# A change to a kernel

A Trainium2 kernel in raw Bass. Each change is traced through the code before it is run; then its result is given, and at the end why.

## The inputs

From the reference program:

~~~python
kernel_name = 'mk_decoder_postln_d1_seqx_r4_4ad5f7'
~~~

The reference program's inputs, by name, type and shape:

~~~text
x: float32 [16, 256, 256]
ctx_1024: float32 [16, 77, 256]
mask_BxSxS2_if1: int32 [16, 256, 77]
L0_attn_Wq: float32 [256, 1024]
L0_attn_Wk: float32 [256, 1024]
L0_attn_Wv: float32 [256, 1024]
L0_attn_Wo: float32 [1024, 256]
L0_attn_Wa: float32 [256, 16]
L0_attn_ba: float32 [16]
L0_xattn_Wq: float32 [256, 256]
L0_xattn_bq: float32 [256]
L0_xattn_Wk: float32 [256, 256]
L0_xattn_bk: float32 [256]
L0_xattn_Wv: float32 [256, 256]
L0_xattn_bv: float32 [256]
L0_xattn_Wo: float32 [256, 256]
L0_xattn_bo: float32 [256]
L0_ffn_router_w: float32 [8, 256]
L0_ffn_gate_w: float32 [8, 256, 512]
L0_ffn_gate_b: float32 [8, 512]
L0_ffn_up_w: float32 [8, 256, 512]
L0_ffn_up_b: float32 [8, 512]
L0_ffn_down_w: float32 [8, 512, 256]
L0_ffn_down_b: float32 [8, 256]
~~~

## The kernel

This version passes the check below. Parts that the changes do not touch are left out, as marked.

~~~python
from contextlib import ExitStack
import concourse.bass as bass
from concourse import mybir
F32 = mybir.dt.float32
F32R = mybir.dt.float32r
BF16 = mybir.dt.bfloat16
I32 = mybir.dt.int32
U32 = mybir.dt.uint32
ALU = mybir.AluOpType
ACT = mybir.ActivationFunctionType
# ... lines 11 to 16 stand in the diff
        self.B, self.N, self.D = x.shape
        self.NB = self.N // P
# ... lines 19 to 23 left out
        self.E, _, self.FF = gate_w.shape
    def semaphore(self, nc, name):
        self.counted.append(nc.alloc_semaphore(name))
# ... lines 27 to 30 left out
        self.counted = []
class CrossInputs:
    def __init__(self, nc, sh, ctx, ctx_in, mask, wq, bq, wk, bk, wv, bv, wo, bo, router_w):
        D, KC, NB, S2, E = sh.D, sh.KC, sh.NB, sh.S2, sh.E
        ROWS = sh.B * S2
# ... lines 36 to 38 left out
        def sb(name, shape, dt=F32):
            return ctx.enter_context(nc.sbuf_tensor(name, shape, dt))
        self.ident = sb("ident", [P, P])
# ... lines 42 to 46 left out
        self.loaded, self.mask_loaded = nc.alloc_semaphore("b_loaded"), nc.alloc_semaphore("b_mask_loaded")
        self.N_LOADS = 3 + KC * KC + 1 + 2 + 2 + 2
        self.KC, self.D, self.ROWS = KC, D, ROWS
    def load(self, sp):
        ctx_in, mask, wq, bq, wk, bk, wv, bv, wo, bo, router_w = self.sources
        KC, D, FULL, LEFT, loaded = self.KC, self.D, self.FULL, self.LEFT, self.loaded
# ... lines 53 to 61 left out
        for col, b_in in ((self.bq_col, bq), (self.bk_col, bk)):
            sp.dma_start(col[:], b_in.rearrange("(k p) -> p k", p=P), allow_slow_non_contiguous=True).then_inc(loaded, 16)
        for rows, b_in in ((self.bv_rows, bv), (self.bo_rows, bo)):
# ... lines 65 to 69 left out
def linear_attention(nc, sh, cross, x, wq, wk, wv, wo, wa, ba, x1_dram, x1_bo_dram):
    B, N, D, H, DH, NB, KC, PAIRS = sh.B, sh.N, sh.D, sh.H, sh.DH, sh.NB, sh.KC, sh.PAIRS
# ... lines 72 to 78 left out
    with ExitStack() as ctx:
        def sb(name, shape, dt=F32):
            return ctx.enter_context(nc.sbuf_tensor(name, shape, dt))
        def ps(name, shape, dt=F32):
            return ctx.enter_context(nc.psum_tensor(name, shape, dt))
        def sem(name):
            return sh.semaphore(nc, name)
# ... lines 86 to 92 left out
        ident, ident_bf = cross.ident, sb("a_ident_bf", [P, P], BF16)
        ones, upto = sb("a_ones", [P, P]), sb("a_upto", [P, P])
        pick_head = sb("a_pick_head", [CP, H, P], BF16)
        x_in, x_res = sb("a_x_in", [P, NB, D]), sb("a_x_res", [P, NB, D])
# ... lines 97 to 111 left out
        resid = sb("a_resid", [P, NB, D])
        stats, mv = sb("a_stats", [P, NB, 6]), sb("a_mv", [P, NB, 2])
        ln_var, rstd = sb("a_ln_var", [P, NB]), sb("a_rstd", [P, NB])
        eps_col, den_eps = sb("a_eps_col", [P, 1]), sb("a_den_eps", [P, 1])
# ... lines 116 to 132 left out
        pool_turns, vec_turns, pe_turns = sem("a_pool_turns"), sem("a_vec_turns"), sem("a_pe_turns")
# ... lines 134 to 144 left out
        keys_summed, o_made, ln_done, rden_done = (
            sem("a_keys_summed"), sem("a_o_made"), sem("a_ln_done"), sem("a_rden_done"))
        oT_done, oT_hi_done, oT_lo_done, y_added = (
            sem("a_oT_done"), sem("a_oT_hi_done"), sem("a_oT_lo_done"), sem("a_y_added"))
        resid_done, ln_step, var_ready, rstd_step, x1_ready, x1_bo_ready = (
            sem("a_resid_done"), sem("a_ln_step"), sem("a_var_ready"), sem("a_rstd_step"), sem("a_x1_ready"), sem("a_x1_bo_ready"))
        block = ctx.enter_context(nc.Block())
# ... lines 152 to 157 left out
        def has(b, ahead):
            return not isinstance(b, int) or 0 <= b + ahead < B
# ... lines 160 to 312 left out
            def root(b):
                act.wait_ge(var_ready, b + 1)
                act.activation(ln_var[:], mv[:, :, 1], ACT.Ln, bias=eps_col[:]).then_inc(rstd_step, 1)
                act.wait_ge(rstd_step, 2 * b + 1)
                act.activation(rstd[:], ln_var[:], ACT.Exp, scale=-0.5).then_inc(rstd_step, 1)
# ... lines 318 to 405 left out
            def normalise(b, g):
                n = b * PAIRS + g
                vec.wait_ge(rden_done, n + 1)
                if exists(b, g, 2):
                    vec.wait_ge(oT_lo_done, n - 1)
                vec.tensor_tensor(oT[g % 2][:], ps_o[g % 2][:, 0, :], rden[g % 2][:], ALU.mult).then_inc(oT_done, 1)
# ... lines 412 to 477 left out
        def _(pe):
# ... lines 479 to 622 left out
# ... lines 623 to 629 stand in the diff
    CB = -(-ROWS // P)
    SEQS = 4
    KCOLS = SEQS * S2
    PAD = 80
    HH = H // 2
    TILES = P // 32
    HT = HH // TILES
    SLOTS = KC * HT
    CHUNKS = H * PAD // P
    GROUPS = ((0, 4), (4, 8), (8, CHUNKS))
# ... lines 640 to 643 left out
    with ExitStack() as ctx:
        def sb(name, shape, dt=F32):
            return ctx.enter_context(nc.sbuf_tensor(name, shape, dt))
        def ps(name, shape, dt=F32):
            return ctx.enter_context(nc.psum_tensor(name, shape, dt))
        def sem(name):
            return sh.semaphore(nc, name)
        ident, pair_mask = cross.ident, sb("b_pair_mask", [P, HT])
# ... lines 652 to 657 left out
        eps_col = sb("b_eps_col", [P, 1])
# ... lines 659 to 662 left out
        x_in, x_bo = sb("b_x_in", [P, NB, D]), sb("b_x_bo", [P, NB, D])
# ... lines 664 to 671 left out
        resid = sb("b_resid", [P, NB, D])
        stats, mv = sb("b_stats", [P, NB, 6]), sb("b_mv", [P, NB, 2])
# ... lines 674 to 679 stand in the diff
        ps_m = ps("b_ps_m", [P, 2, N])
# ... lines 681 to 686 stand in the diff
# ... lines 687 to 690 left out
        x2_stored, vec_turns = sem("b_x2_stored"), sem("b_vec_turns")
        pool_turns = sem("b_pool_turns")
# ... lines 693 to 697 left out
        y_made, y_kept = sem("b_y_made"), sem("b_y_kept")
        ln_step, var_ready, rstd_step, x2_ready = sem("b_ln_step"), sem("b_var_ready"), sem("b_rstd_step"), sem("b_x2_ready")
        x2T_made, x2T_kept, lg_made, lg_kept = sem("b_x2T_made"), sem("b_x2T_kept"), sem("b_lg_made"), sem("b_lg_kept")
# ... lines 701 to 707 stand in the diff
# ... lines 708 to 717 left out
        def has(b, ahead):
            return not isinstance(b, int) or 0 <= b + ahead < B
# ... lines 720 to 728 left out
        def _(sp):
# ... lines 730 to 743 left out
            def load_v(b, par):
                if has(b, -2):
                    sp.wait_ge(o_made, b - 1)
                for h, k0, k1, row, slot in value_pieces():
                    col = h % (HH // 2) * DK
                    sp.dma_start(v_now[par][row:row + k1 - k0, :, slot, col:col + DK],
                                 v_seqs[b][k0:k1, :, h // 2 % 2, h // SLOTS, h % 2, :])\
# ... lines 751 to 758 stand in the diff
# ... lines 759 to 779 left out
# ... lines 780 to 788 stand in the diff
            pool.affine_select(out=first_half[:], in_=first_half[:], compare_op=ALU.is_ge, fill=0.0, base=0,
                               pattern=[[-32, TILES]], channel_multiplier=1).then_inc(consts_step, 1)
            pool.wait_ge(consts_step, 3)
            pool.affine_select(out=first_half[:], in_=first_half[:], compare_op=ALU.is_ge, fill=0.0, base=DK - 1,
                               pattern=[[32, TILES]], channel_multiplier=-1).then_inc(consts_step, 1)
# ... lines 794 to 869 left out
            def normalise(b):
                act.wait_ge(var_ready, b + 1)
                act.activation(ln_var[:], mv[:, :, 1], ACT.Ln, bias=eps_col[:]).then_inc(rstd_step, 1)
                act.wait_ge(rstd_step, 4 * b + 1)
                act.activation(rstd[:], ln_var[:], ACT.Exp, scale=-0.5).then_inc(rstd_step, 1)
                act.wait_ge(rstd_step, 4 * b + 2)
                act.activation(minus_rstd[:], rstd[:], ACT.Copy, scale=-1.0).then_inc(rstd_step, 1)
                act.wait_ge(rstd_step, 4 * b + 3)
                for blk in range(NB):
                    ins = act.activation(shift[:, blk:blk + 1], mv[:, blk, 0:1], ACT.Copy, scale=minus_rstd[:, blk:blk + 1])
                ins.then_inc(rstd_step, 1)
                act.wait_ge(rstd_step, 4 * b + 4)
                if has(b, -1):
                    act.wait_ge(x2_stored, 32 * b)
                    act.wait_ge(x2T_made, b)
                for blk in range(NB):
                    ins = act.activation(x2[:, blk, :], resid[:, blk, :], ACT.Identity, bias=shift[:, blk:blk + 1],
                                         scale=rstd[:, blk:blk + 1])
                ins.then_inc(x2_ready, 1)
# ... lines 889 to 980 left out
            def statistics(b):
                vec.wait_ge(y_kept, b + 1)
                for blk in range(NB):
                    vec.bn_stats(stats[:, blk, :], resid[:, blk, :]).then_inc(ln_step, 1)
                vec.wait_ge(ln_step, NB * b + NB)
                vec.sem_inc(vec_turns, 1)
                for blk in range(NB):
                    ins = vec.bn_aggr(mv[:, blk, :], stats[:, blk, :])
                ins.then_inc(var_ready, 1)
# ... lines 990 to 1179 left out
class Plan:
    def __init__(self, sh):
        self.T, self.HALF = 512, 256
        self.SHIFT = self.T.bit_length() - 1
        self.TOKENS = sh.B * sh.N
        self.BLOCKS = self.TOKENS // P
        self.BIGS = 2 * self.TOKENS // self.T
        self.HALVES = self.halves_needed(sh.E)
        self.TILES = self.BIGS + self.HALVES
        self.ROWS = self.BIGS * self.T + self.HALVES * self.HALF
        self.COLS = self.ROWS // P
# ... lines 1191 to 1193 left out
        for spare in range(self.BIGS + 1):
# ... lines 1195 to 1201 left out
    def blocks(self, t):
        return (self.T if not isinstance(t, int) or t < self.BIGS else self.HALF) // P
    def first_block(self, t):
        if not isinstance(t, int) or t <= self.BIGS:
            return t * (self.T // P)
        return (self.BIGS * self.T + (t - self.BIGS) * self.HALF) // P
    def blocks_of_parity(self, t, turn):
# ... lines 1209 to 1215 stand in the diff
        def sb(name, shape, dt=F32):
            return ctx.enter_context(nc.sbuf_tensor(name, shape, dt))
        def sem(name):
            return sh.semaphore(nc, name)
        shifted, probs, rest = sb("r_shifted", [P, NBK, E]), sb("r_probs", [P, NBK, E]), sb("r_rest", [P, NBK, E])
        same, key = sb("r_same", [P, NBK, E]), sb("r_key", [P, NBK, E])
# ... lines 1222 to 1224 left out
        col, rcol = sb("r_col", [P, NBK]), sb("r_rcol", [P, NBK])
        order = sb("r_order", [P, E])
# ... lines 1227 to 1229 left out
        before, ones = sb("r_before", [P, P]), sb("r_ones", [P, P])
        sums = [sb(f"r_sums{k}", [P, NBK, E]) for k in range(2)]
        in_block, rank = sb("r_in_block", [P, NBK, E]), sb("r_rank", [P, NBK, E])
        slot_f, slot_i = sb("r_slot_f", [P, NBK]), sb("r_slot_i", [P, NBK], I32)
        full_i, extra, some = sb("r_full_i", [P, E], I32), sb("r_extra", [P, E]), sb("r_some", [P, E])
        kinds = [sb(f"r_kinds{k}", [P, 3, E]) for k in range(2)]
# ... lines 1236 to 1248 stand in the diff
            pool.iota(tile_no_i[:, 0:BIGS], pattern=[[1, BIGS]], base=0, channel_multiplier=0).then_inc(consts_step, 1)
            pool.iota(tile_no_i[:, BIGS:TILES], pattern=[[1, TILES - BIGS]], base=0, channel_multiplier=0).then_inc(consts_step, 1)
            pool.memset(ones[:], 1.0).then_inc(consts_step, 1)
            pool.wait_ge(consts_step, 4)
            pool.affine_select(out=before[:], in_=ones[:], compare_op=ALU.is_gt, fill=0.0, base=0,
                               pattern=[[1, P]], channel_multiplier=-1).then_inc(consts_ready, 1)
        @block.scalar
        def _(act):
            act.wait_ge(shifted_done, 1)
            act.activation(probs[:], shifted[:], ACT.Exp).then_inc(exp_done, 1)
        @block.tensor
        def _(pe):
            pe.wait_ge(picks_ready, 1)
            pe.wait_ge(consts_ready, 1)
            flat = both[:].rearrange("p n e -> p (n e)")
            pe.matmul(ps_rank[:, 0, :], before[:], flat, start=True, stop=True)
            pe.matmul(ps_rank[:, 1, :], ones[:], flat, start=True, stop=True).then_inc(ranked, 1)
        @block.vector
        def _(vec):
            steps = [0]
            def link(ins):
                steps[0] += 1
                ins.then_inc(step, 1)
                vec.wait_ge(step, steps[0])
# ... lines 1273 to 1285 left out
            for k, left in ((0, probs), (1, rest)):
                link(vec.tensor_reduce(top[k][:], left[:], AX.X, ALU.max))
                link(vec.tensor_tensor(same[:], left[:], over(top[k][:]), ALU.is_equal))
                link(vec.tensor_tensor(key[:], same[:], each_block(order[:]), ALU.mult))
# ... lines 1290 to 1295 stand in the diff
            vec.wait_ge(picks_ready, 1)
            link(vec.tensor_scalar(tot[:], tot[:], 1e-9, None, ALU.add))
# ... lines 1298 to 1303 stand in the diff
            a, b = sums
# ... lines 1305 to 1355 left out
            link(vec.tensor_tensor(rank[:], rank[:], each_block(shift[:]), ALU.add))
            link(vec.tensor_tensor(rank[:], rank[:], in_big[:], ALU.add))
# ... lines 1358 to 1365 stand in the diff
                link(vec.scalar_tensor_tensor(slot_row[k][:], slot_col[k][:], -float(P), slot_f[:], ALU.mult, ALU.add))
            for n, tiles in enumerate((slice(0, BIGS), slice(BIGS, TILES))):
                link(vec.tensor_scalar(expert_of[:, tiles], tile_no[:, tiles], a[:, n, 0:1], None, ALU.is_ge))
                for e in range(1, E - 1):
# ... lines 1370 to 1376 stand in the diff
    TB, FC = T // P, FF // P
    NBK, COLS = plan.BLOCKS, plan.COLS
    HOT = 8
    BATCHES = 2 * NBK // HOT
    with ExitStack() as ctx:
        def sb(name, shape, dt=F32):
            return ctx.enter_context(nc.sbuf_tensor(name, shape, dt))
        def ps(name, shape, dt=F32):
            return ctx.enter_context(nc.psum_tensor(name, shape, dt))
        def sem(name):
            return sh.semaphore(nc, name)
        def sems(name):
            return [sem(f"{name}{n}") for n in range(2)]
# ... lines 1390 to 1393 left out
        gu_hi, gu_lo = ([sb(f"e_gu_{x}{n}", [P, KC, 2 * FF], F32R) for n in range(2)] for x in ("hi", "lo"))
# ... lines 1395 to 1401 stand in the diff
        col_hot = [sb(f"e_col_hot{n}", [P, HOT, COLS], F32R) for n in range(2)]
        token = sb("e_token", [P, COLS])
# ... lines 1404 to 1408 left out
        y_out = [sb(f"e_y_out{n}", [P, TB, D]) for n in range(2)]
        ps_x = [ps(f"e_ps_x{k}", [P, T]) for k in range(KC)]
        ps_g, ps_u, ps_y = ([ps(f"e_ps_{x}{n}", [P, 512]) for n in range(2)] for x in "guy")
        rows_loaded, table_turned, table_ready = sem("e_rows_loaded"), sem("e_table_turned"), sem("e_table_ready")
        where_loaded, sp_turns, pool_turns = sem("e_where_loaded"), sem("e_sp_turns"), sem("e_pool_turns")
        vec_turns = sem("e_vec_turns")
        gu_loaded, dn_loaded, b_loaded = sems("e_gu_loaded"), sems("e_dn_loaded"), sems("e_b_loaded")
        x_loaded, y_stored = sems("e_x_loaded"), sems("e_y_stored")
        counts_ready, count_step = sem("e_counts_ready"), sem("e_count_step")
        hot_ready, hot_used, token_kept, index_ready = (
            sem("e_hot_ready"), sem("e_hot_used"), sem("e_token_kept"), sems("e_index_ready"))
        gu_hi_done, gu_lo_done, dn_hi_done, dn_lo_done = (
            sems("e_gu_hi_done"), sems("e_gu_lo_done"), sems("e_dn_hi_done"), sems("e_dn_lo_done"))
# ... lines 1422 to 1428 stand in the diff
            for t in range(2):
# ... lines 1430 to 1435 left out
        def has(t, ahead):
            return not isinstance(t, int) or 0 <= t + ahead < TILES
        def rounds(t):
            return first_block(t) // 2 if isinstance(t, int) else t * (TB // 2)
        @block.sync
        def _(sp):
# ... lines 1442 to 1449 left out
            def load_gate_up(e, par):
                for n, w in enumerate((gate_w, up_w)):
                    sp.dma_start(gu_raw[par][:, :, n * FF:(n + 1) * FF],
                                 w[bass.ds(e, 1)].rearrange("a (k p) f -> p (a k) f", p=P)).then_inc(gu_loaded[par], 16)
# ... lines 1454 to 1469 stand in the diff
                    sp.wait_ge(gu_lo_done[par], turn + 1)
                    load_gate_up(e, par)
                    sp.wait_ge(dn_lo_done[par], turn + 1)
# ... lines 1473 to 1497 stand in the diff
                for blk in range(blocks(t)):
                    pool.indirect_dma_start(x_in[par][:, blk, :], None, x2_dram,
                                            bass.IndirectOffsetOnAxis(index[par][:, blk:blk + 1], 0))\
                        .then_inc(x_loaded[par], 16)
            def low_parts(par, turn):
                pool.wait_ge(gu_hi_done[par], turn + 1)
                pool.sem_inc(pool_turns, 1)
                for k in range(KC):
                    for cols in (slice(0, FF), slice(FF, 2 * FF)):
# ... lines 1507 to 1521 stand in the diff
                act.wait_ge(gu_loaded[par], 16 * GU_LOADS * (turn + 1))
# ... lines 1523 to 1536 left out
            def tile(t, par, turn):
                rows = blocks(t) * P
                def gates(f):
# ... lines 1540 to 1542 left out
                    act.activation(gate[n][:, 0:rows], ps_g[n][:, 0:rows], ACT.Silu, bias=bias[par][:, 0, f:f + 1]).then_inc(gate_done[n], 1)
                def hid_high(f):
                    n, m = f % 2, t * (FC // 2) + f // 2
# ... lines 1546 to 1558 stand in the diff
                for f in range(2, FC):
# ... lines 1560 to 1563 left out
            gu_high(0, 0, 0)
# ... lines 1565 to 1570 stand in the diff
                vec.wait_ge(x_hi, t + 1)
                rows = blocks(t) * P
                for k in range(KC):
                    ins = vec.tensor_tensor(xT_lo[par][:, k, 0:rows], ps_x[k][:, 0:rows], xT_hi[par][:, k, 0:rows].bitcast(F32),
# ... lines 1575 to 1581 stand in the diff
                    vec.tensor_tensor(y_out[par][:, blk, :], ps_y[n][:, 0:D], dn_bias[par][:], ALU.add).then_inc(y_kept[n], 1)
            def dn_low(par, turn):
                vec.wait_ge(dn_hi_done[par], turn + 1)
# ... lines 1585 to 1593 stand in the diff
                def hidden(f):
# ... lines 1595 to 1610 left out
                if has(t, 2):
# ... lines 1612 to 1626 stand in the diff
                    vec.wait_ge(hot_used, i - 1)
                vec.tensor_tensor(row_hot[i % 2][:], count[:].unsqueeze(1).to_broadcast([P, HOT, P]),
                                  slot_row[k][:, first:first + HOT].unsqueeze(2).to_broadcast([P, HOT, P]), ALU.is_equal)
                for j in range(HOT):
                    n = first + j
                    ins = vec.tensor_scalar(col_hot[i % 2][:, j, :], count[:, 0:COLS], slot_col[k][:, n:n + 1],
# ... lines 1633 to 1643 stand in the diff
        @block.tensor
        def _(pe):
            pe.wait_ge(rows_loaded, 32)
            pe.transpose(ps_y[0][:, 0:2 * E * FC], bias_rows[:], ident[0:2 * E * FC, 0:2 * E * FC]).then_inc(table_turned, 1)
# ... lines 1648 to 1693 left out
# ... lines 1694 to 1796 stand in the diff
        sh = Shapes(x, Wq, ctx_1024, gate_w)
# ... lines 1798 to 1822 stand in the diff
def kernel(**inputs):
# ... lines 1824 to 1828 left out
    for name in _INS:
        a = _np.ascontiguousarray(inputs[name])
        arrays[f"in_{name}"] = a
        args.append(nc.dram_tensor(f"in_{name}", a.shape, mybir.dt.from_np(a.dtype), kind="ExternalInput").ap())
# ... lines 1833 to 1835 left out
~~~

## The check

Each version is built for the chip and then run in the instruction-level simulator with its race detector on. The run must end, and the outputs must be finite and agree with the reference within bounds. A version can fail by a data race, a semaphore race, a deadlock, NaN or inf, wrong values, a read of memory that it has not written, or a refusal by the build. The simulator fills memory that was never written with NaN and refuses most reads of bytes that still belong to an earlier tile.

## Change 1, to the kernel above

~~~diff
--- before.py
+++ after.py
@@ -11,6 +11,7 @@
 AX = mybir.AxisListType
 P = 128
 LN_EPS = 1e-5
+META = 4
 class Shapes:
     def __init__(self, x, wq, ctx, gate_w):
         self.counted = []
@@ -623,7 +624,7 @@
             add_y(B - 1, PAIRS - 3)
             add_y(B - 1, PAIRS - 2)
             add_y(B - 1, PAIRS - 1)
-def cross_attention(nc, sh, cross, x1_dram, x1_bo_dram, mask, x2_dram, x2_all, logits_all):
+def cross_attention(nc, sh, cross, x1_dram, x1_bo_dram, mask, x2_dram, sum_dram, logits_all):
     B, N, D, H, NB, KC, S2, E = sh.B, sh.N, sh.D, sh.H, sh.NB, sh.KC, sh.S2, sh.E
     DK = D // H
     ROWS = B * S2
@@ -674,6 +675,7 @@
         ln_var, rstd = sb("b_ln_var", [P, NB]), sb("b_rstd", [P, NB])
         minus_rstd, shift = sb("b_minus_rstd", [P, NB]), sb("b_shift", [P, NB])
         x2, x2T = sb("b_x2", [P, NB, D]), sb("b_x2T", [P, KC, N])
+        spare = sb("b_spare", [P, D + META])
         v_dram = nc.dram_tensor("b_v_scratch", [ROWS, D], F32).ap()
         ps_s = ps("b_ps_s", [P, TILES, 512])
         ps_t = ps("b_ps_t", [P, 2, 512])
@@ -681,6 +683,7 @@
         ps_o = ps("b_ps_o", [P, 2, N])
         ps_lg = ps_m[:, 0, 0:NB * E].rearrange("p (n e) -> p n e", n=NB)
         loaded, mask_loaded = cross.loaded, cross.mask_loaded
+        spare_ready, spare_stored = sem("b_spare_ready"), sem("b_spare_stored")
         consts_step, consts_ready = sem("b_consts_step"), sem("b_consts_ready")
         w_turned, w_kept = sem("b_w_turned"), sem("b_w_kept")
         cT_made, cT_kept, kk_made, kk_kept, vv_made, vv_kept = (
@@ -701,7 +704,8 @@
         block = ctx.enter_context(nc.Block())
         x1_rows = x1_dram.rearrange("b (k p) d -> b p k d", p=P)
         x1_bo_rows = x1_bo_dram.rearrange("b (k p) d -> b p k d", p=P)
-        x2_rows = x2_dram.rearrange("b (k p) d -> b p k d", p=P)
+        x2_rows = x2_dram[0:B * N, 0:D].rearrange("(b k p) d -> b p k d", b=B, p=P)
+        sum_rows = sum_dram[0:B * N, :].rearrange("(b k p) d -> b p k d", b=B, p=P)
         mask_rows = mask.rearrange("b (k p) s -> b p k s", p=P)
         v_seqs = v_dram.rearrange("(b s) (t c r j d) -> b s c t r j d", s=S2, t=KC, c=2, r=2, j=HT)
         FULL, LEFT, N_LOADS = cross.FULL, cross.LEFT, cross.N_LOADS
@@ -751,8 +755,11 @@
                         .then_inc(v_loaded[par], 16)
             def store_x2(b):
                 sp.wait_ge(x2_ready, b + 1)
-                sp.dma_start(x2_all[:, bass.ts(b, NB), :], x2[:]).then_inc(x2_stored, 16)
+                sp.dma_start(sum_rows[b], x2[:]).then_inc(x2_stored, 16)
                 sp.dma_start(x2_rows[b], x2[:]).then_inc(x2_stored, 16)
+            sp.wait_ge(spare_ready, 1)
+            sp.dma_start(x2_dram[B * N:B * N + P, :], spare[:]).then_inc(spare_stored, 16)
+            sp.dma_start(sum_dram[B * N:B * N + P, :], spare[:, 0:D]).then_inc(spare_stored, 16)
             sp.dma_start(x_in[:], x1_rows[0]).then_inc(x_in_loaded, 16)
             sp.dma_start(x_bo[:], x1_bo_rows[0]).then_inc(x_bo_loaded, 16)
             sp.wait_ge(kk_kept, KC)
@@ -780,9 +787,11 @@
             all_sequences(sp, sequence)
             store_x2(B - 2)
             store_x2(B - 1)
+            sp.wait_ge(spare_stored, 32)
             sp.wait_ge(x2_stored, 32 * B)
         @block.gpsimd
         def _(pool):
+            pool.memset(spare[:], 0.0).then_inc(spare_ready, 1)
             pool.memset(first_half[:], 1.0).then_inc(consts_step, 1)
             pool.memset(eps_col[:], LN_EPS).then_inc(consts_step, 1)
             pool.wait_ge(consts_step, 2)
@@ -1209,7 +1218,7 @@
         if not isinstance(t, int) or t < self.BIGS:
             return self.T // P * (turn + 1)
         return (self.BIGS // 2 * self.T + (turn + 1 - self.BIGS // 2) * self.HALF) // P
-def route_tokens(nc, sh, plan, logits, slots, slot_col, slot_row, gates, tile_table):
+def route_tokens(nc, sh, plan, logits, slot_col, slot_row, x2_dram, expert_of, tile_table):
     E, D = sh.E, sh.D
     NBK, T, HALF, BIGS, TILES = plan.BLOCKS, plan.T, plan.HALF, plan.BIGS, plan.TILES
     with ExitStack() as ctx:
@@ -1236,13 +1245,19 @@
         base, fits, used = sb("r_base", [P, 2]), sb("r_fits", [P, 2, E]), sb("r_used", [P, 2, E])
         ends = [sb(f"r_ends{k}", [P, 2, E]) for k in range(2)]
         firsts, limit, shift = sb("r_firsts", [P, 2, E]), sb("r_limit", [P, E]), sb("r_shift", [P, E])
-        expert_of = sb("r_expert_of", [P, TILES])
+        gates = [sb(f"r_gates{k}", [P, NBK]) for k in range(2)]
+        meta = sb("r_meta", [P, NBK, META])
         ps_rank = ctx.enter_context(nc.psum_tensor("r_ps_rank", [P, 2, NBK * E], F32))
         consts_step, consts_ready, step = sem("r_consts_step"), sem("r_consts_ready"), sem("r_step")
         shifted_done, exp_done, picks_ready, ranked = (
             sem("r_shifted_done"), sem("r_exp_done"), sem("r_picks_ready"), sem("r_ranked"))
-        slots_ready = sem("r_slots_ready")
+        meta_ready, meta_stored = sem("r_meta_ready"), sem("r_meta_stored")
         block = ctx.enter_context(nc.Block())
+        @block.sync
+        def _(sp):
+            sp.wait_ge(meta_ready, 1)
+            sp.dma_start(x2_dram[0:plan.TOKENS, D:D + META].rearrange("(n p) m -> p n m", p=P), meta[:]).then_inc(meta_stored, 16)
+            sp.wait_ge(meta_stored, 16)
         @block.gpsimd
         def _(pool):
             pool.iota(order_i[:], pattern=[[-1, E]], base=E, channel_multiplier=0).then_inc(consts_step, 1)
@@ -1290,6 +1305,7 @@
                 link(vec.tensor_reduce(col[:], key[:], AX.X, ALU.max))
                 link(vec.tensor_tensor(picked[k][:], key[:], over(col[:]), ALU.is_equal))
                 if k == 0:
+                    link(vec.tensor_scalar(meta[:, :, 2], col[:], -1.0, float(E), ALU.mult, ALU.add))
                     link(vec.scalar_tensor_tensor(rest[:], picked[0][:], -2.0, probs[:], ALU.mult, ALU.add))
             link(vec.tensor_tensor(both[:], picked[0][:], picked[1][:], ALU.add))
             vec.tensor_tensor(tot[:], top[0][:], top[1][:], ALU.add).then_inc(picks_ready, 1)
@@ -1298,6 +1314,9 @@
             link(vec.reciprocal(rcol[:], tot[:]))
             for k in range(2):
                 link(vec.tensor_tensor(gates[k][:], top[k][:], rcol[:], ALU.mult))
+            link(vec.tensor_tensor(meta[:, :, 0], gates[0][:], gates[1][:], ALU.subtract))
+            link(vec.tensor_copy(meta[:, :, 3], gates[0][:]))
+            vec.tensor_copy(meta[:, :, 1], gates[1][:]).then_inc(meta_ready, 1)
             vec.wait_ge(ranked, 1)
             link(vec.tensor_copy(in_block[:], ps_rank[:, 0, :].rearrange("p (n e) -> p n e", e=E)))
             link(vec.tensor_copy(sums[0][:], ps_rank[:, 1, :].rearrange("p (n e) -> p n e", e=E)))
@@ -1358,8 +1377,6 @@
             for k in range(2):
                 link(vec.tensor_tensor(key[:], picked[k][:], rank[:], ALU.mult))
                 link(vec.tensor_reduce(slot_f[:], key[:], AX.X, ALU.add))
-                vec.tensor_copy(slots[k][:], slot_f[:]).then_inc(slots_ready, 1)
-                vec.wait_ge(slots_ready, k + 1)
                 link(vec.tensor_copy(slot_i[:], slot_f[:]))
                 link(vec.tensor_scalar(slot_i[:], slot_i[:], P.bit_length() - 1, None, ALU.logical_shift_right))
                 link(vec.tensor_copy(slot_col[k][:], slot_i[:]))
@@ -1370,7 +1387,7 @@
                     link(vec.scalar_tensor_tensor(expert_of[:, tiles], tile_no[:, tiles], a[:, n, e:e + 1],
                                                   expert_of[:, tiles], ALU.is_ge, ALU.add))
             link(vec.tensor_copy(tile_table[:], expert_of[0:1, :]))
-def run_experts(nc, sh, plan, ident, x2_dram, slot_col, slot_row, tile_table, gate_w, gate_b, up_w, up_b, down_w, down_b, y_sorted):
+def run_experts(nc, sh, plan, ident, x2_dram, slot_col, slot_row, expert_of, tile_table, gate_w, gate_b, up_w, up_b, down_w, down_b, sum_dram):
     E, D, FF, KC = sh.E, sh.D, sh.FF, sh.KC
     T, BIGS, TILES = plan.T, plan.BIGS, plan.TILES
     blocks, first_block = plan.blocks, plan.first_block
@@ -1395,7 +1412,11 @@
         dn_hi, dn_lo = ([sb(f"e_dn_{x}{n}", [P, FC, D], F32R) for n in range(2)] for x in ("hi", "lo"))
         bias = [sb(f"e_bias{n}", [P, 2, FC]) for n in range(2)]
         dn_bias = [sb(f"e_dn_bias{n}", [P, D]) for n in range(2)]
-        x_in = [sb(f"e_x_in{n}", [P, TB, D]) for n in range(2)]
+        x_in = [sb(f"e_x_in{n}", [P, TB, D + META]) for n in range(2)]
+        share = [sb(f"e_share{n}", [P, TB]) for n in range(2)]
+        target = [sb(f"e_target{n}", [P, TB], U32) for n in range(2)]
+        spare_i, spare = sb("e_spare_i", [P, COLS], I32), sb("e_spare", [P, COLS])
+        used = sb("e_used", [P, COLS])
         count_i, count = sb("e_count_i", [P, P], I32), sb("e_count", [P, P])
         number_i, number = sb("e_number_i", [P, NBK], I32), sb("e_number", [P, NBK])
         row_hot = [sb(f"e_row_hot{n}", [P, HOT, P], F32R) for n in range(2)]
@@ -1422,7 +1443,8 @@
         x_turned, x_hi, x_lo = sem("e_x_turned"), sem("e_x_hi"), sem("e_x_lo")
         gu_made, gate_done, hid_done, hid_hi_done, hid_lo_done = (
             sems("e_gu_made"), sems("e_gate_done"), sems("e_hid_done"), sems("e_hid_hi_done"), sems("e_hid_lo_done"))
-        y_made, y_kept = sems("e_y_made"), sems("e_y_kept")
+        y_made, y_kept, y_scaled = sems("e_y_made"), sems("e_y_kept"), sem("e_y_scaled")
+        share_step, share_ready, target_ready = sem("e_share_step"), sem("e_share_ready"), sem("e_target_ready")
         block = ctx.enter_context(nc.Block())
         GU_LOADS, B_LOADS = 2, 2
         def all_tiles(eng, tile):
@@ -1454,16 +1476,13 @@
             def load_down(e, par):
                 sp.dma_start(dn_raw[par][:], down_w[bass.ds(e, 1)].rearrange("a (f p) d -> p (a f) d", p=P))\
                     .then_inc(dn_loaded[par], 16)
-            def load_biases(e, par):
+            def load_biases(e, t, par):
+                if has(t, -2):
+                    for n in range(2):
+                        sp.wait_ge(y_kept[n], rounds(t - 1))
                 sp.dma_start(bias[par][:], bias_table[:, :, bass.ds(e, 1), :].rearrange("p n a f -> p n (a f)"))\
                     .then_inc(b_loaded[par], 16)
                 sp.dma_start(dn_bias[par][:], down_b[bass.ds(e, 1), :].to_broadcast([P, D])).then_inc(b_loaded[par], 16)
-            def store(t, par):
-                for n in range(2):
-                    sp.wait_ge(y_kept[n], rounds(t + 1))
-                sp.dma_start(y_sorted[bass.ds(first_block(t) * P, blocks(t) * P), :].rearrange("(k p) d -> p k d", p=P),
-                             y_out[par][:, 0:blocks(t), :])\
-                    .then_inc(y_stored[par], 16)
             def tile(t, par, turn):
                 if has(t, 2):
                     e_next, e = experts(t, 1, 2, t + 2)
@@ -1473,25 +1492,23 @@
                     load_down(e, par)
                 elif has(t, 1):
                     e_next, = experts(t, 1, 1, t + 2)
-                if has(t, -1):
-                    store(t - 1, 1 - par)
                 if has(t, 1):
-                    load_biases(e_next, 1 - par)
+                    load_biases(e_next, t + 1, 1 - par)
             e0, e1 = experts(0, 0, 2, 1)
             load_gate_up(e0, 0)
             load_down(e0, 0)
             load_gate_up(e1, 1)
             load_down(e1, 1)
             sp.wait_ge(table_ready, 1)
-            load_biases(e0, 0)
+            load_biases(e0, 0, 0)
             all_tiles(sp, tile)
-            store(TILES - 1, (TILES - 1) % 2)
             for par in range(2):
-                sp.wait_ge(y_stored[par], 16 * ((TILES + 1 - par) // 2))
+                sp.wait_ge(y_stored[par], 16 * plan.blocks_of_parity(TILES - 1 - (TILES - 1 - par) % 2, (TILES - 1 - par) // 2))
         @block.gpsimd
         def _(pool):
             pool.iota(count_i[:], pattern=[[1, P]], base=0, channel_multiplier=0).then_inc(counts_ready, 1)
-            pool.iota(number_i[:], pattern=[[P, NBK]], base=0, channel_multiplier=1).then_inc(counts_ready, 1)
+            pool.iota(number_i[:], pattern=[[P, NBK]], base=1, channel_multiplier=1).then_inc(counts_ready, 1)
+            pool.iota(spare_i[:], pattern=[[0, COLS]], base=plan.TOKENS + 1, channel_multiplier=1).then_inc(counts_ready, 1)
             def gather_rows(t, par, turn):
                 pool.wait_ge(index_ready[par], turn + 1)
                 pool.sem_inc(pool_turns, 1)
@@ -1507,15 +1524,27 @@
                         ins = pool.tensor_tensor(gu_lo[par][:, k, cols], gu_raw[par][:, k, cols],
                                                  gu_hi[par][:, k, cols].bitcast(F32), ALU.subtract)
                 ins.then_inc(gu_lo_done[par], 1)
+            def add_rows(t, par, turn):
+                pool.wait_ge(y_scaled, first_block(t + 1))
+                pool.wait_ge(target_ready, t + 1)
+                if has(t, -1):
+                    pool.wait_ge(y_stored[1 - par], 16 * plan.blocks_of_parity(t - 1, turn - 1 + par))
+                pool.sem_inc(pool_turns, 1)
+                for blk in range(blocks(t)):
+                    pool.indirect_dma_start(sum_dram, bass.IndirectOffsetOnAxis(target[par][:, blk:blk + 1], 0),
+                                            y_out[par][:, blk, :], None).then_inc(y_stored[par], 16)
             def tile(t, par, turn):
                 if has(t, 1):
                     low_parts(1 - par, turn + par)
+                if has(t, -1):
+                    add_rows(t - 1, 1 - par, turn - 1 + par)
                 if has(t, 2):
                     gather_rows(t + 2, par, turn + 1)
             low_parts(0, 0)
             gather_rows(0, 0, 0)
             gather_rows(1, 1, 0)
             all_tiles(pool, tile)
+            add_rows(TILES - 1, (TILES - 1) % 2, (TILES - 1) // 2)
         @block.scalar
         def _(act):
             def gu_high(t, par, turn):
@@ -1546,13 +1575,23 @@
                     act.wait_ge(hid_done[n], m + 1)
                     act.wait_ge(y_made[1], rounds(t))
                     act.copy(hid_hi[:, f, 0:rows], hid[n][:, 0:rows]).then_inc(hid_hi_done[n], 1)
+                def scale_y(blk):
+                    act.wait_ge(y_kept[blk % 2], rounds(t - 1) + blk // 2 + 1)
+                    act.activation(y_out[1 - par][:, blk, :], y_out[1 - par][:, blk, :], ACT.Copy,
+                                   scale=share[1 - par][:, blk:blk + 1]).then_inc(y_scaled, 1)
                 if has(t, 1):
                     gu_high(t + 1, 1 - par, turn + par)
                 act.wait_ge(b_loaded[par], 16 * B_LOADS * (turn + 1))
                 gates(0)
                 gates(1)
+                if has(t, -1):
+                    act.wait_ge(share_ready, t)
+                    for blk in range(blocks(t - 1) - 1):
+                        scale_y(blk)
                 hid_high(0)
                 hid_high(1)
+                if has(t, -1):
+                    scale_y(blocks(t - 1) - 1)
                 if has(t, 1):
                     x_high(t + 1, 1 - par)
                     dn_high(t + 1, 1 - par, turn + par)
@@ -1565,6 +1604,12 @@
             dn_high(0, 0, 0)
             x_high(0, 0)
             all_tiles(act, tile)
+            last = TILES - 1
+            act.wait_ge(share_ready, TILES)
+            for blk in range(blocks(last)):
+                act.wait_ge(y_kept[blk % 2], rounds(last) + blk // 2 + 1)
+                act.activation(y_out[last % 2][:, blk, :], y_out[last % 2][:, blk, :], ACT.Copy,
+                               scale=share[last % 2][:, blk:blk + 1]).then_inc(y_scaled, 1)
         @block.vector
         def _(vec):
             def x_low(t, par):
@@ -1575,7 +1620,9 @@
                                             ALU.subtract)
                 ins.then_inc(x_lo, 1)
             def keep_y(t, par, turn):
-                vec.wait_ge(y_stored[par], 16 * turn)
+                if has(t, -2):
+                    vec.wait_ge(y_stored[par], 16 * plan.blocks_of_parity(t - 2, turn - 1))
+                vec.tensor_copy(target[par][:, 0:blocks(t)], token[:, bass.ds(first_block(t), blocks(t))]).then_inc(target_ready, 1)
                 for blk in range(blocks(t)):
                     n = blk % 2
                     vec.wait_ge(y_made[n], rounds(t) + blk // 2 + 1)
@@ -1585,9 +1632,18 @@
                 vec.sem_inc(vec_turns, 1)
                 vec.tensor_tensor(dn_lo[par][:], dn_raw[par][:], dn_hi[par][:].bitcast(F32), ALU.subtract)\
                     .then_inc(dn_lo_done[par], 1)
+            def shares(t, par):
+                if has(t, -2):
+                    vec.wait_ge(y_scaled, first_block(t - 1))
+                nb = blocks(t)
+                vec.scalar_tensor_tensor(share[par][:, 0:nb], x_in[par][:, 0:nb, D + 2], expert_of[:, bass.ds(t, 1)],
+                                         x_in[par][:, 0:nb, D], ALU.is_equal, ALU.mult).then_inc(share_step, 1)
+                vec.wait_ge(share_step, t + 1)
+                vec.tensor_tensor(share[par][:, 0:nb], share[par][:, 0:nb], x_in[par][:, 0:nb, D + 1], ALU.add).then_inc(share_ready, 1)
             def tile_index(t, par):
                 if has(t, -2):
                     vec.wait_ge(x_turned, t - 1)
+                    vec.wait_ge(share_ready, t - 1)
                 vec.tensor_copy(index[par][:, 0:blocks(t)], token[:, bass.ds(first_block(t), blocks(t))]).then_inc(index_ready[par], 1)
             def tile(t, par, turn):
                 rows = blocks(t) * P
@@ -1612,15 +1668,17 @@
                     tile_index(t + 2, par)
                 if has(t, 1):
                     x_low(t + 1, 1 - par)
+                    shares(t + 1, 1 - par)
                 for f in range(2, FC):
                     hidden(f)
                     hid_low(f)
                 if has(t, 1):
                     dn_low(1 - par, turn + par)
-            vec.wait_ge(counts_ready, 2)
+            vec.wait_ge(counts_ready, 3)
             vec.tensor_copy(count[:], count_i[:]).then_inc(count_step, 1)
             vec.tensor_copy(number[:], number_i[:]).then_inc(count_step, 1)
-            vec.wait_ge(count_step, 2)
+            vec.tensor_copy(spare[:], spare_i[:]).then_inc(count_step, 1)
+            vec.wait_ge(count_step, 3)
             for i in range(BATCHES):
                 k, first = i // (BATCHES // 2), i % (BATCHES // 2) * HOT
                 if i >= 2:
@@ -1633,11 +1691,14 @@
                                             number[:, n:n + 1], ALU.is_equal, ALU.mult)
                 ins.then_inc(hot_ready, 1)
             vec.wait_ge(hot_used, BATCHES)
-            vec.tensor_copy(token[:], ps_u[0][:, 0:COLS]).then_inc(token_kept, 1)
+            vec.scalar_tensor_tensor(used[:], ps_u[0][:, 0:COLS], 0.0, spare[:], ALU.is_equal, ALU.mult).then_inc(token_kept, 1)
             vec.wait_ge(token_kept, 1)
+            vec.scalar_tensor_tensor(token[:], ps_u[0][:, 0:COLS], -1.0, used[:], ALU.add, ALU.add).then_inc(token_kept, 1)
+            vec.wait_ge(token_kept, 2)
             tile_index(0, 0)
             tile_index(1, 1)
             x_low(0, 0)
+            shares(0, 0)
             dn_low(0, 0)
             all_tiles(vec, tile)
             keep_y(TILES - 1, (TILES - 1) % 2, (TILES - 1) // 2)
@@ -1694,103 +1755,93 @@
             turn_x(0, 0, 0)
             all_tiles(pe, tile)
             down(TILES - 1, (TILES - 1) % 2, (TILES - 1) // 2)
-def combine(nc, sh, plan, x2_all, slots, gates, y_sorted, out):
+def combine(nc, sh, plan, sum_dram, out):
     D, NBK = sh.D, plan.BLOCKS
-    G = 2
+    G = 4
     GROUPS = NBK // G
-    BUFS = 4
+    ON_ACT = (0, 1)
+    ON_VEC, ON_POOL = 2, 3
     with ExitStack() as ctx:
         def sb(name, shape, dt=F32):
             return ctx.enter_context(nc.sbuf_tensor(name, shape, dt))
         def sem(name):
             return sh.semaphore(nc, name)
-        def sems(name):
-            return [sem(f"{name}{n}") for n in range(BUFS)]
-        y = [[sb(f"f_y{par}_{k}", [P, G, D]) for k in range(2)] for par in range(BUFS)]
-        resid = [sb(f"f_resid{par}", [P, G, D]) for par in range(BUFS)]
-        stats = [sb(f"f_stats{par}", [P, G, 6]) for par in range(BUFS)]
-        mv = [sb(f"f_mv{par}", [P, G, 2]) for par in range(BUFS)]
-        ln_var, rstd = ([sb(f"f_{x}{par}", [P, G]) for par in range(BUFS)] for x in ("ln_var", "rstd"))
+        rows = [sb(f"f_rows{i}", [P, G, D]) for i in range(GROUPS)]
+        stats, mv = sb("f_stats", [P, NBK, 6]), sb("f_mv", [P, NBK, 2])
+        ln_var, rstd, shift = sb("f_ln_var", [P, NBK]), sb("f_rstd", [P, NBK]), sb("f_shift", [P, NBK])
         eps_col = sb("f_eps_col", [P, 1])
-        gathered, added, normed, var_ready, stored = (
-            sems("f_gathered"), sems("f_added"), sems("f_normed"), sems("f_var_ready"), sems("f_stored"))
-        eps_ready, step, ln_step, rstd_ready = sem("f_eps_ready"), sem("f_step"), sem("f_ln_step"), sems("f_rstd_ready")
-        vec_turns = sem("f_vec_turns")
+        loaded = [sem(f"f_loaded{i}") for i in range(GROUPS)]
+        eps_ready, counted, var_ready, ln_done, rstd_ready, shift_ready = (
+            sem("f_eps_ready"), sem("f_counted"), sem("f_var_ready"), sem("f_ln_done"), sem("f_rstd_ready"), sem("f_shift_ready"))
+        act_done, vec_done, pool_done, stored = sem("f_act_done"), sem("f_vec_done"), sem("f_pool_done"), sem("f_stored")
+        pool_turns, vec_turns = sem("f_pool_turns"), sem("f_vec_turns")
         block = ctx.enter_context(nc.Block())
+        sum_rows = sum_dram[0:NBK * P, :].rearrange("(n p) d -> p n d", p=P)
         out_rows = out.rearrange("b (k p) d -> p (b k) d", p=P)
+        def cols(i):
+            return slice(i * G, (i + 1) * G)
+        @block.sync
+        def _(sp):
+            for i in range(GROUPS):
+                sp.dma_start(rows[i][:], sum_rows[:, cols(i), :]).then_inc(loaded[i], 16)
+            for i in range(GROUPS):
+                sp.wait_ge(act_done, i + 1)
+                sp.wait_ge(vec_done, i + 1)
+                sp.wait_ge(pool_done, i + 1)
+                sp.dma_start(out_rows[:, cols(i), :], rows[i][:]).then_inc(stored, 16)
+            sp.wait_ge(stored, 16 * GROUPS)
+        @block.vector
+        def _(vec):
+            def statistics(i):
+                vec.wait_ge(loaded[i], 16)
+                for j in range(G):
+                    vec.bn_stats(stats[:, i * G + j, :], rows[i][:, j, :]).then_inc(counted, 1)
+                vec.wait_ge(counted, G * (i + 1))
+                vec.sem_inc(vec_turns, 1)
+                for j in range(G):
+                    ins = vec.bn_aggr(mv[:, i * G + j, :], stats[:, i * G + j, :])
+                ins.then_inc(var_ready, 1)
+            def normalise(i):
+                vec.wait_ge(rstd_ready, i + 1)
+                vec.scalar_tensor_tensor(shift[:, cols(i)], mv[:, cols(i), 0], -1.0, rstd[:, cols(i)], ALU.mult, ALU.mult)\
+                    .then_inc(shift_ready, 1)
+                n = i * G + ON_VEC
+                vec.tensor_scalar(rows[i][:, ON_VEC, :], rows[i][:, ON_VEC, :], mv[:, n, 0:1], rstd[:, n:n + 1],
+                                  ALU.subtract, ALU.mult).then_inc(vec_done, 1)
+            for i in range(GROUPS):
+                statistics(i)
+                if i:
+                    normalise(i - 1)
+            normalise(GROUPS - 1)
+        @block.scalar
+        def _(act):
+            act.preload_act_table_set("natural_log_exp_and_others")
+            act.wait_ge(eps_ready, 1)
+            def root(i):
+                act.wait_ge(var_ready, i + 1)
+                act.activation(ln_var[:, cols(i)], mv[:, cols(i), 1], ACT.Ln, bias=eps_col[:]).then_inc(ln_done, 1)
+                act.wait_ge(ln_done, i + 1)
+                act.activation(rstd[:, cols(i)], ln_var[:, cols(i)], ACT.Exp, scale=-0.5).then_inc(rstd_ready, 1)
+            def normalise(i):
+                act.wait_ge(shift_ready, i + 1)
+                for j in ON_ACT:
+                    n = i * G + j
+                    ins = act.activation(rows[i][:, j, :], rows[i][:, j, :], ACT.Identity, bias=shift[:, n:n + 1], scale=rstd[:, n:n + 1])
+                ins.then_inc(act_done, 1)
+            for i in range(GROUPS):
+                root(i)
+                if i:
+                    normalise(i - 1)
+            normalise(GROUPS - 1)
         @block.gpsimd
         def _(pool):
             pool.memset(eps_col[:], LN_EPS).then_inc(eps_ready, 1)
             for i in range(GROUPS):
-                par, turn = i % BUFS, i // BUFS
-                if turn:
-                    pool.wait_ge(added[par], turn * G)
-                for j in range(G):
-                    for k in range(2):
-                        n = i * G + j
-                        pool.indirect_dma_start(y[par][k][:, j, :], None, y_sorted,
-                                                bass.IndirectOffsetOnAxis(slots[k][:, n:n + 1], 0))\
-                            .then_inc(gathered[par], 16)
-        @block.scalar
-        def _(act):
-            act.preload_act_table_set("natural_log_exp_and_others")
-            act.wait_ge(eps_ready, 1)
-            with act.Fori(0, GROUPS // BUFS) as turn:
-                for par in range(BUFS):
-                    act.wait_ge(var_ready[par], turn + 1)
-                    act.activation(ln_var[par][:], mv[par][:, :, 1], ACT.Ln, bias=eps_col[:]).then_inc(ln_step, 1)
-                    act.wait_ge(ln_step, turn * BUFS + par + 1)
-                    act.activation(rstd[par][:], ln_var[par][:], ACT.Exp, scale=-0.5).then_inc(rstd_ready[par], 1)
-        @block.vector
-        def _(vec):
-            def add_rows(turn, par):
-                first = (turn * BUFS + par) * G
-                vec.wait_ge(gathered[par], 16 * 2 * G * (turn + 1))
-                vec.wait_ge(stored[par], 16 * turn)
-                for j in range(G):
-                    n = first + j
-                    vec.scalar_tensor_tensor(resid[par][:, j, :], y[par][0][:, j, :], gates[0][:, bass.ds(n, 1)],
-                                             x2_all[:, bass.ds(n, 1), :].rearrange("p n d -> p (n d)"),
-                                             ALU.mult, ALU.add).then_inc(step, 1)
-                for j in range(G):
-                    n = first + j
-                    vec.wait_ge(step, (turn * BUFS + par) * 2 * G + G + j)
-                    ins = vec.scalar_tensor_tensor(resid[par][:, j, :], y[par][1][:, j, :], gates[1][:, bass.ds(n, 1)],
-                                                   resid[par][:, j, :], ALU.mult, ALU.add)
-                    ins.then_inc(step, 1)
-                vec.wait_ge(step, (turn * BUFS + par + 1) * 2 * G)
-                for j in range(G):
-                    vec.bn_stats(stats[par][:, j, :], resid[par][:, j, :]).then_inc(added[par], 1)
-                vec.wait_ge(added[par], G * (turn + 1))
-                vec.sem_inc(vec_turns, 1)
-                for j in range(G):
-                    ins = vec.bn_aggr(mv[par][:, j, :], stats[par][:, j, :])
-                ins.then_inc(var_ready[par], 1)
-            def normalise(turn, par):
-                vec.wait_ge(rstd_ready[par], turn + 1)
-                for j in range(G):
-                    ins = vec.tensor_scalar(resid[par][:, j, :], resid[par][:, j, :], mv[par][:, j, 0:1],
-                                            rstd[par][:, j:j + 1], ALU.subtract, ALU.mult)
-                ins.then_inc(normed[par], 1)
-            def groups(turn, first):
-                for par in range(BUFS):
-                    add_rows(turn, par)
-                    if par:
-                        normalise(turn, par - 1)
-                    elif not first:
-                        normalise(turn - 1, BUFS - 1)
-            groups(0, True)
-            with vec.Fori(1, GROUPS // BUFS) as turn:
-                groups(turn, False)
-            normalise(GROUPS // BUFS - 1, BUFS - 1)
-        @block.sync
-        def _(sp):
-            with sp.Fori(0, GROUPS // BUFS) as turn:
-                for par in range(BUFS):
-                    sp.wait_ge(normed[par], turn + 1)
-                    sp.dma_start(out_rows[:, bass.ds((turn * BUFS + par) * G, G), :], resid[par][:]).then_inc(stored[par], 16)
-            for par in range(BUFS):
-                sp.wait_ge(stored[par], 16 * GROUPS // BUFS)
+                n = i * G + ON_POOL
+                pool.wait_ge(rstd_ready, i + 1)
+                pool.sem_inc(pool_turns, 1)
+                pool.tensor_scalar(rows[i][:, ON_POOL, :], rows[i][:, ON_POOL, :], mv[:, n, 0:1], rstd[:, n:n + 1],
+                                   ALU.subtract, ALU.mult).then_inc(pool_done, 1)
 def decoder_layer(nc, x, ctx_1024, mask, Wq, Wk, Wv, Wo, Wa, ba, xWq, xbq, xWk, xbk, xWv, xbv, xWo, xbo,
                   router_w, gate_w, gate_b, up_w, up_b, down_w, down_b, out):
     with ExitStack() as ctx:
@@ -1798,25 +1849,23 @@
         plan = Plan(sh)
         x1_dram = nc.dram_tensor("x1_rows", list(x.shape), F32).ap()
         x1_bo_dram = nc.dram_tensor("x1_bo_rows", list(x.shape), F32).ap()
-        x2_dram = nc.dram_tensor("x2_rows", list(x.shape), F32).ap()
-        y_sorted = nc.dram_tensor("y_sorted", [plan.ROWS, sh.D], F32).ap()
+        x2_dram = nc.dram_tensor("x2_rows", [plan.TOKENS + P, sh.D + META], F32).ap()
+        sum_dram = nc.dram_tensor("sum_rows", [plan.TOKENS + P, sh.D], F32).ap()
         def sb(name, shape, dt=F32):
             return ctx.enter_context(nc.sbuf_tensor(name, shape, dt))
-        slots = [sb(f"slots{k}", [P, plan.BLOCKS], U32) for k in range(2)]
         slot_col, slot_row = ([sb(f"slot_{x}{k}", [P, plan.BLOCKS]) for k in range(2)] for x in ("col", "row"))
-        gates = [sb(f"gates{k}", [P, plan.BLOCKS]) for k in range(2)]
+        expert_of = sb("expert_of", [P, plan.TILES])
         tile_table = sb("tile_table", [1, plan.TILES], I32)
         cross = CrossInputs(nc, sh, ctx, ctx_1024, mask, xWq, xbq, xWk, xbk, xWv, xbv, xWo, xbo, router_w)
         linear_attention(nc, sh, cross, x, Wq, Wk, Wv, Wo, Wa, ba, x1_dram, x1_bo_dram)
         sh.end_stage(nc)
-        x2_all = sb("x2_all", [P, plan.BLOCKS, sh.D])
         logits_all = sb("logits_all", [P, plan.BLOCKS, sh.E])
-        cross_attention(nc, sh, cross, x1_dram, x1_bo_dram, mask, x2_dram, x2_all, logits_all)
+        cross_attention(nc, sh, cross, x1_dram, x1_bo_dram, mask, x2_dram, sum_dram, logits_all)
         sh.end_stage(nc)
-        route_tokens(nc, sh, plan, logits_all, slots, slot_col, slot_row, gates, tile_table)
-        run_experts(nc, sh, plan, cross.ident, x2_dram.rearrange("b n d -> (b n) d"), slot_col, slot_row, tile_table,
-                    gate_w, gate_b, up_w, up_b, down_w, down_b, y_sorted)
-        combine(nc, sh, plan, x2_all, slots, gates, y_sorted, out)
+        route_tokens(nc, sh, plan, logits_all, slot_col, slot_row, x2_dram, expert_of, tile_table)
+        run_experts(nc, sh, plan, cross.ident, x2_dram, slot_col, slot_row, expert_of, tile_table,
+                    gate_w, gate_b, up_w, up_b, down_w, down_b, sum_dram)
+        combine(nc, sh, plan, sum_dram, out)
 _INS = ["x", "ctx_1024", "mask_BxSxS2_if1"] + ["L0_attn_" + n for n in ("Wq", "Wk", "Wv", "Wo", "Wa", "ba")] \
     + ["L0_xattn_" + n for n in ("Wq", "bq", "Wk", "bk", "Wv", "bv", "Wo", "bo")] \
     + ["L0_ffn_" + n for n in ("router_w", "gate_w", "gate_b", "up_w", "up_b", "down_w", "down_b")]
~~~

### Trace

1. The diff in order.
- `META = 4`.
- Cross-attention: `x2_all` goes. `store_x2` writes `sum_rows` and `x2_rows` (x2_dram columns 0:D). `spare` is zeroed by Pool and stored in rows B*N..B*N+127 of both tensors, with `spare_ready` and `spare_stored`.
- Routing: `slots` and `slots_ready` go. `meta` is new, written to x2_dram columns D:D+4, with `meta_ready` and `meta_stored`. `expert_of` becomes persistent.
- Experts, buffers: `x_in` widens by 4; `share`, `target`, `spare_i`, `spare` and `used` are new; `number` starts at 1.
- Experts, SP: `store` goes and `load_biases` gains a wait.
- Experts, Pool: `add_rows` scatters `y_out` into `sum_dram`.
- Experts, ACT: `scale_y`. DVE: `shares`, `target` and a two-step `token`.
- Combine: rewritten to load `sum_dram` and normalise on ACT, DVE and Pool.
- Top level: the DRAM tensors get TOKENS+128 rows.

2. Are the spare rows written before they are read? `pool.memset(spare[:], 0.0).then_inc(spare_ready, 1)` precedes the SP stores, and SP ends on `spare_stored` 32 and `x2_stored` 32*B. The two `store_x2` DMAs give 32 per b. Data rows and spare rows are disjoint. This closes.

3. Is `meta` complete and correct? `order` is E-e, so `col` is E-e0 and `meta[:, :, 2]` is -col+E = e0. Column 0 is g0-g1, column 1 is g1, column 3 is g0. The first writes are linked, the last increments `meta_ready`, and SP waits before its DMA and then waits for 16. All four columns are written.

4. Does `token` name the right row? `number` is token+1, so a used slot sums to token+1 and an empty one to 0. `used` = (ps==0)*(TOKENS+1+p), then token = ps-1+used: a used slot gives token, an empty one TOKENS+p. The largest target is TOKENS+127, the last allocated row. `token_kept` 1 orders the second operation behind the first, each has one PSUM tensor input, and `counts_ready` 3 matches three iotas. Could PE overwrite ps_u between the two reads? PE's wait is left out, but tile 0's gate and up products need x parts that come after `index_ready`, which DVE raises only after `token_kept` 2.

5. `share`: (e0 == expert_of[t])*(g0-g1)+g1 gives g0 for the first pick and g1 for the second. A spare row holds zeros in columns D to D+2, so its share is 0. `share_step` is t+1 on trip t: 1, 2, ..., TILES. Is `x_in` landed for DVE? `x_low(t)` waits `x_hi`, which derives from the transposes of the loaded rows. Is `x_in` overwritten too early? `tile_index(t)` waits `share_ready` t-1, so shares of tile t-2 are complete. For t=2 that is 1, raised by shares(0). This closes.

6. `y_out`, `target` and `share` reuse. `keep_y(2)` waits `y_stored[0]` at 16*blocks_of_parity(0,0) = 64 with four blocks, equal to the four scatters of tile 0. A middle tile t=4 (a big one) waits 16*4*2 = 128, again exact. `shares(2)` waits `y_scaled` at first_block(1) = 4, all of tile 0. ACT waits `share_ready` t for tile t-1, and the last tile uses TILES. SP's final waits use the last tile of each parity with turn (TILES-1-par)//2, so the totals match.

7. Can `scale_y` close a cycle? ACT issues both gates first, then scales all blocks but one, then makes two hid parts, then scales the last. `hid_high` already required `y_made[1]` at rounds(t), so the down products of t-1 do not need this tile's hid parts. The exact placement of `keep_y` in DVE's tile is left out. Pool's `add_rows(t-1)` follows `low_parts` of t+1, whose high part ACT issues before it scales. The printed lines show no cycle.

8. `load_biases(e, t+1, 1-par)` waits `y_kept` for rounds(t), meaning tile t-1 has been kept and its bias slot is free. This replaces the ordering that `store` gave.

9. What does the scatter do to `sum_dram`? Before it, row r holds x2[r]. The design needs sum[r] = x2[r] + g0*y0[r] + g1*y1[r], since `combine` has no other addend: it reads `rows` from `sum_rows` and goes straight to `bn_stats`. The line is `pool.indirect_dma_start(sum_dram, bass.IndirectOffsetOnAxis(target[par][:, blk:blk + 1], 0), y_out[par][:, blk, :], None)`. Only destination, offset, source and a None source offset are given; no add operation is named. Could add be the default? The gather is the same call with the same four operands and no operation, `pool.indirect_dma_start(x_in[par][:, blk, :], None, x2_dram, ...)`. It must be a plain copy, because `x_in` starts unwritten and later holds old rows. So the scatter is a plain copy too.

10. One token followed through. Token r has experts in tiles 2 and 9. `store_x2` puts x2[r] in its row. Tile 2 overwrites it with share*y of that expert. Tile 9 overwrites that with its own share*y. `combine` normalises only this last term: the residual and one expert's contribution are gone. LayerNorm removes scale and mean, but not the missing x2. Every token has two picks, so every row is wrong by far more than rounding.

11. Are the scatters ordered? Tile t waits the full `y_stored[1 - par]` of tile t-1, so one token's two writes are ordered. Within a tile a real token appears once. Empty slots of two blocks with the same p both target TOKENS+p with nothing between the two DMAs: tile 0 with fewer than 257 used slots has blocks 2 and 3 colliding. Both write share 0 times a finite y, and no output reads those rows. The Trainium skill page "DMA: Bandwidth & Descriptors" says DMAs on one queue are not ordered, so this is a real overlap on filler rows. Whether a detector resolves indirect targets that finely is not shown.

12. Combine: `loaded[i]` 16, `counted` G*(i+1), then `var_ready`, `ln_done`, `rstd_ready` and `shift_ready` each step by one per group. ACT takes blocks 0 and 1, DVE 2, Pool 3: disjoint slices, all in SBUF, so Pool is legal. SP waits for all three before storing. NBK being a multiple of 4 follows from the old loop's groups of 8.

13. Weighing. The synchronisation of real data rows holds. The certain fault on every schedule is the scatter that replaces instead of adding; the numbers stay finite, since y and share are finite and the rows are written. The overlap of filler rows is a possible race report that would come earlier, but depends on how the detector treats indirect writes. The forecast is finite, wrong values.

Verdict before the run: it gives wrong values (chance of passing: 4 in 100).

### Result

The version failed with a data race.

~~~text
RaceCondition: Single-core race (core 0)
WRITE(sum_rows) without proper synchronization with prior op WRITE(sum_rows) that updates e_y_stored1 to 304, but this WRITE only waited on e_y_stored1 >= 256 since its last clear or decrement (32 increments before that are not counted). Both are SDMA packets (numbered per (queue, engine) ring, over the whole run, in the order their producers registered them): prior is packet #86 on SWDGE queue 0 (qPoolDynamic) engine 0; current is packet #87 on SWDGE queue 0 (qPoolDynamic) engine 0: same ring (engine 0), but no packet from #86 up to (not including) #87 carries DMB or WB, and a bit on the late [cut]
Prior Instruction I-16950 :  PL DMACopy out=[dt.float32@sum_rows_set:[[256, 4224], [1, 256]]] in=[dt.float32@e_y_out1_set+512:[[1024, 128], [1, 256]], dt.uint32@e_target1_set+2:[[4, 128], [1, 1]], R[Pool_last_index_16948]] queue=qPoolDynamic mode=Copy oob_is_err=True cce_op=AluOpType.bypass single_packet=False ant_dge_precooked=False  update:S[e_y_stored1]+=16
Current Instruction I-16953 :  PL DMACopy out=[dt.float32@sum_rows_set:[[256, 4224], [1, 256]]] in=[dt.float32@e_y_out1_set+768:[[1024, 128], [1, 256]], dt.uint32@e_target1_set+3:[[4, 128], [1, 1]], R[Pool_last_index_16951]] queue=qPoolDynamic mode=Copy oob_is_err=True cce_op=AluOpType.bypass single_packet=False ant_dge_precooked=False  update:S[e_y_stored1]+=16
~~~

## Trying a fix

Step 11 found it: scatters I-16950 and I-16953, blocks 2 and 3 of one tile, hit equal filler rows; the second needs `e_y_stored1` at 304 but waited on 256. The cut message's `cce_op=AluOpType.bypass` also confirms step 9. The repair tried here orders blocks and adds old rows.

~~~diff
--- before.py
+++ after.py
@@ -1418,4 +1418,5 @@
         spare_i, spare = sb("e_spare_i", [P, COLS], I32), sb("e_spare", [P, COLS])
         used = sb("e_used", [P, COLS])
+        old_rows = sb("e_old_rows", [P, TB, D])
         count_i, count = sb("e_count_i", [P, P], I32), sb("e_count", [P, P])
         number_i, number = sb("e_number_i", [P, NBK], I32), sb("e_number", [P, NBK])
@@ -1446,4 +1447,5 @@
         y_made, y_kept, y_scaled = sems("e_y_made"), sems("e_y_kept"), sem("e_y_scaled")
         share_step, share_ready, target_ready = sem("e_share_step"), sem("e_share_ready"), sem("e_target_ready")
+        old_loaded, rows_added = sem("e_old_loaded"), sem("e_rows_added")
         block = ctx.enter_context(nc.Block())
         GU_LOADS, B_LOADS = 2, 2
@@ -1532,4 +1534,14 @@
                 pool.sem_inc(pool_turns, 1)
                 for blk in range(blocks(t)):
+                    pool.indirect_dma_start(old_rows[:, blk, :], None, sum_dram,
+                                            bass.IndirectOffsetOnAxis(target[par][:, blk:blk + 1], 0))\
+                        .then_inc(old_loaded, 16)
+                pool.wait_ge(old_loaded, 16 * first_block(t + 1))
+                pool.tensor_tensor(y_out[par][:, 0:blocks(t), :], y_out[par][:, 0:blocks(t), :],
+                                   old_rows[:, 0:blocks(t), :], ALU.add).then_inc(rows_added, 1)
+                pool.wait_ge(rows_added, t + 1)
+                for blk in range(blocks(t)):
+                    if blk:
+                        pool.wait_ge(y_stored[par], 16 * (plan.blocks_of_parity(t, turn) - blocks(t) + blk))
                     pool.indirect_dma_start(sum_dram, bass.IndirectOffsetOnAxis(target[par][:, blk:blk + 1], 0),
                                             y_out[par][:, blk, :], None).then_inc(y_stored[par], 16)
~~~

Each scatter now waits for the previous block, 304 for the reported pair. Pool gathers the old rows after the preceding tile's scatters, adds them to `y_out` and then writes, so the residual and both expert terms survive. The 4 KiB buffer fits in the space `x2_all` freed. Two more semaphores and register-valued waits are the new risk, together with any fault in the left-out lines that the race hid. Pool's new waits depend only on its own work, so no cycle appears. Chance of passing: 77 in 100.

The patched version passed the check.

The run confirms the patch as a whole in the simulator; it was not run on a chip, and neither half was run alone, so the waits and the addition of old rows are not proven separately. The fault is cured with more order than needed: the waits also part scatters of one tile whose real rows differ, giving up their overlap. Each tile also gains one gather per block and an add on Pool.

## Why change 1 failed

The rule is in the DMA page of the Trainium skill: within one ring, a write after an earlier write is not ordered. Separately from the reported race, a DMA given no add operation replaces its destination. Before the change `store` wrote disjoint rows of `y_sorted`, and `combine` added the terms. On a chip the reported overlap is harmless by the code: `combine` reads only `sum_dram[0:NBK * P, :]`, and nothing in change 1 reads the filler rows of `sum_dram`. The patch does gather them, but their sums go back only to filler rows.

The trace in hindsight. Step 11 reached the pair, "Empty slots of two blocks with the same p both target TOKENS+p", and the page's rule, but left it open with "Whether a detector resolves indirect targets that finely is not shown". Step 13 then ranked the value fault first because it was certain, so its forecast of finite, wrong values, and the verdict with it, was false. The check runs with the race detector on, and the run stopped at the overlap before any value was compared. In this check, harmless data does not excuse an unordered overlap.

The example in step 11 holds, and the overlap is wider than it. Partition 127 of block 2 is slot 383 of the tile, so in a four-block tile filled from slot 0, blocks 2 and 3 collide on at least one row with any count below 384 used slots.

Step 9 holds on the copy: the message shows `AluOpType.bypass`. The wrong values of step 10 were never reached by a run. The patched version adds the old rows on Pool and waits between blocks, so it has neither fault.

To carry over. When padding slots of an indirect scatter are given dummy rows, check that scatters in flight together name distinct rows, or put a wait between them, even if nobody reads those rows; an unordered overlap fails the race check before values are compared.
